# A change to a kernel

A Trainium2 kernel in raw Bass. Each change is traced through the code before it is run; then its result is given, and at the end why.

## The inputs

The reference program's inputs, by name, type and shape:

~~~text
L0_attn_x: float32 [16, 256, 128]
L0_attn_Wq: float32 [128, 128]
L0_attn_Wk: float32 [128, 128]
L0_attn_Wv: float32 [128, 128]
L0_attn_Wbeta: float32 [128, 4]
L0_attn_Wo: float32 [128, 128]
L0_attn_g_norm: float32 [32]
L0_ffn_W_r: float32 [128, 128]
L0_ffn_W_k: float32 [128, 128]
L0_ffn_W_v: float32 [128, 128]
L0_ffn_mu_r: float32 [128]
L0_ffn_mu_k: float32 [128]
L1_attn_Wq: float32 [8, 16, 128, 64]
L1_attn_bq: float32 [8, 16, 64]
L1_attn_Wk: float32 [8, 16, 128, 64]
L1_attn_bk: float32 [8, 16, 64]
L1_attn_Wv: float32 [8, 16, 128, 64]
L1_attn_bv: float32 [8, 16, 64]
L1_attn_Wo: float32 [8, 1024, 128]
L1_attn_bo: float32 [8, 128]
L1_attn_ln1_s: float32 [8, 128]
L1_attn_ln1_b: float32 [8, 128]
L1_attn_W1: float32 [8, 128, 512]
L1_attn_b1: float32 [8, 512]
L1_attn_W2: float32 [8, 512, 128]
L1_attn_b2: float32 [8, 128]
L1_attn_ln2_s: float32 [8, 128]
L1_attn_ln2_b: float32 [8, 128]
L1_ffn_weight: float32 [128, 128]
L1_ffn_ln_gamma: float32 [128]
L1_ffn_ln_beta: float32 [128]
L2_attn_Wq: float32 [128, 128]
L2_attn_bq: float32 [128]
L2_attn_Wk: float32 [128, 128]
L2_attn_bk: float32 [128]
L2_attn_Wv: float32 [128, 128]
L2_attn_bv: float32 [128]
L2_ffn_wi_w: float32 [512, 128]
L2_ffn_wo_w: float32 [128, 512]
L2_ffn_lora_As: float32 [8, 16, 128]
L2_ffn_lora_Bs: float32 [8, 512, 16]
L2_ffn_top_k_indices: int32 [2]
L2_ffn_top_k_values: float32 [2]
L3_attn_Wq: float32 [128, 128]
L3_attn_bq: float32 [128]
L3_attn_Wk: float32 [128, 128]
L3_attn_bk: float32 [128]
L3_attn_Wv: float32 [128, 128]
L3_attn_bv: float32 [128]
L3_attn_Wpos: float32 [128, 128]
L3_attn_Wout: float32 [128, 128]
L3_attn_bout: float32 [128]
L3_attn_u_bias: float32 [16, 8]
L3_attn_v_bias: float32 [16, 8]
L3_attn_ln_gamma: float32 [128]
L3_attn_ln_beta: float32 [128]
L3_ffn_w_gate: float32 [352, 128]
L3_ffn_w_up: float32 [352, 128]
L3_ffn_w_down: float32 [128, 352]
~~~

## The kernel

This version passes the check below. Parts that the changes do not touch are left out, as marked.

~~~python
import math
from contextlib import ExitStack
import concourse.bass as bass
import numpy as np
from concourse import mybir
F32 = mybir.dt.float32
I32 = mybir.dt.int32
BF16 = mybir.dt.bfloat16
ALU = mybir.AluOpType
ACT = mybir.ActivationFunctionType
AX = mybir.AxisListType
P = 128
B, T, D = 16, 256, 128
QT = 4
GT = QT * P
G = B * T // GT
NQ = GT // T
TQ = T // P
C_IDENT = 0
# ... lines 20 to 60 left out
class Ev:
    def __init__(self, sem, per=1, credit=0, base=0):
        self.sem, self.per, self.credit, self.base = sem, per, credit, base
    def wait(self, eng, t, k=None):
        eng.wait_ge(self.sem, t * self.per + ((self.per if k is None else k) + self.credit + self.base))
    def wait_free(self, eng, t, k=None):
        eng.wait_ge(self.sem, t * self.per + ((self.per if k is None else k) + self.base))
    def ended(self, groups):
        return self.base + self.credit + groups * self.per
    def grant(self, eng):
        eng.sem_inc(self.sem, self.credit)
class Step:
    def __init__(self, ev, at):
        self.sem, self.ev, self.at = ev.sem, ev, at
    def wait(self, eng, t, b=None):
        self.ev.wait(eng, t, self.at[(b or len(self.at)) - 1])
def over_groups(eng, parts, gate=None, opening=None):
    most = max(lag for lag, _ in parts)
    first = most + most % 2
    def slot(s):
        if s == most and gate:
            gate()
        for lag, fn in parts:
            if 0 <= s - lag < G:
                fn(s - lag, (s - lag) % 2)
    if opening:
        opening()
    for s in range(first):
        slot(s)
    if most == first and gate:
        gate()
    with eng.Fori(0, (G - first) // 2) as j:
        if opening:
            opening()
        for v in range(2):
            for lag, fn in parts:
# ... lines 97 to 103 stand in the diff
                fn(s - lag, (s - lag) % 2)
    def one_layer(layer, low):
        parts = parts_of(layer)
        opening()
        for s in range(G):
            if s < len(hooks):
                hooks[s](layer)
            slot(parts, s, low, G)
    one_layer(0, 0)
    with eng.Fori(1, layers) as layer:
        one_layer(layer, -G)
    parts = parts_of(layers - 1)
# ... lines 116 to 121 stand in the diff
    with ctx:
        def sb(name, shape, dt=F32):
            return ctx.enter_context(nc.sbuf_tensor(name, shape, dt))
        def sem(name):
            return ctx.enter_context(nc.semaphore(name))
        grants = []
        evs, after_stage = {}, {"a0": "attn0"}
        def ev(name, per=1, credit=0, by=None, after=None):
            old = evs.get(after)
            if old:
                e = Ev(old.sem, per, credit, old.ended(G * stages.count(after_stage[after[:2]])) - credit)
            else:
                e = Ev(sem(name), per, credit)
                if credit:
                    grants.append((by, e))
            evs[name] = e
            return e
        arena = sb("arena", [P, ARENA])
        taken = {}
        def stage_memory(stage):
            def scratch(name, shape):
                size = math.prod(shape[1:])
                at = taken.get(stage, 0)
                taken[stage] = at + size
                assert taken[stage] <= ARENA, (stage, name, taken[stage])
                a = arena[0:shape[0], at:at + size]
# ... lines 148 to 152 left out
        bank = ctx.enter_context(nc.psum_tensor("bank", [P, 8, 512], F32))
        x = sb("x", [P, B * TQ, D])
        table = sb("const_table", [P, C_ALL])
        ident = table[:, C_IDENT:C_IDENT + P]
# ... lines 157 to 163 left out
        def tiles(g):
            return x[:, bass.ds(g * QT, QT), :]
# ... lines 166 to 178 left out
        x_written = ev("x_written", credit=2, by="vector")
        ln_stats = ev("ln_stats", per=2)
        ln_rstd = ev("ln_rstd", per=2)
# ... lines 182 to 184 left out
        def apart(eng):
            eng.sem_inc(passed[eng.engine], 1)
        def second_ln(n, eps, rep, apply_scale=None):
# ... lines 188 to 197 left out
            def rstd_pool(g, u):
                ln2_stats.wait(nc.gpsimd, g + rep * G)
                apart(nc.gpsimd)
                nc.gpsimd.tensor_scalar(rstd2[:, u, :], meanvar2[:, u, :, 1], eps, 1.0, ALU.add, ALU.mult)\
                    .then_inc(ln2_rstd.sem, 1)
                ln2_rstd.wait(nc.gpsimd, g + rep * G, 1)
                nc.gpsimd.tensor_tensor(rstd2[:, u, :], rstd2[:, u, :], neghalf[:, 0:QT], ALU.pow)\
                    .then_inc(ln2_rstd.sem, 1)
            def apply_dve(g, u):
                ln2_rstd.wait(nc.vector, g + rep * G)
# ... lines 208 to 212 left out
            def transpose_pe(g, u):
                ln2_applied.wait(nc.tensor, g + rep * G)
                xt_ready.wait_free(nc.tensor, g + n * G)
                for q in range(QT):
                    last = nc.tensor.transpose(bank[:, u, q * P:(q + 1) * P], zn[:, u, q, :], ident)
                last.then_inc(xt_psum.sem, 1)
            return stats_dve, rstd_pool, apply_dve, transpose_pe
        def ln_steps(n, eps, src=None):
            def t(g):
                return g + n * G
            def stats_dve(g, u):
                if n:
                    x_written.wait(nc.vector, t(g) - G)
# ... lines 226 to 233 left out
            def rstd_pool(g, u):
                ln_stats.wait(nc.gpsimd, t(g))
                apart(nc.gpsimd)
                nc.gpsimd.tensor_scalar(rstd[:, u, :], meanvar[:, u, :, 1], eps, 1.0, ALU.add, ALU.mult)\
                    .then_inc(ln_rstd.sem, 1)
                ln_rstd.wait(nc.gpsimd, t(g), 1)
                nc.gpsimd.tensor_tensor(rstd[:, u, :], rstd[:, u, :], neghalf[:, 0:QT], ALU.pow)\
                    .then_inc(ln_rstd.sem, 1)
            def apply_dve(g, u):
                ln_rstd.wait(nc.vector, t(g))
# ... lines 244 to 248 left out
            def transpose_pe(g, u):
                ln_applied.wait(nc.tensor, t(g))
                xt_ready.wait_free(nc.tensor, t(g))
                for q in range(QT):
                    last = nc.tensor.transpose(bank[:, u, q * P:(q + 1) * P], xn[:, u, q, :], ident)
# ... lines 254 to 264 left out
        def gate(eng, n):
            if n:
                return lambda: x_written.wait(eng, n * G - 1)
# ... lines 268 to 300 left out
        def ffn0(n, rep):
            stats_dve, rstd_pool, apply_dve, transpose_pe, copy_act = ln_steps(n, 1e-5)
# ... lines 303 to 332 left out
            def add_dve(g, u):
# ... lines 334 to 340 left out
                nc.vector.scalar_tensor_tensor(tiles(g), rv, 0.5, tiles(g), ALU.mult, ALU.add)\
                    .then_inc(x_written.sem, 1)
# ... lines 343 to 346 left out
        if used & {"ffn1", "attn3"}:
# ... lines 348 to 352 left out
            ln2_rstd = ev("ln2_rstd", per=2)
            ln2_applied = ev("ln2_applied", credit=2, by="vector")
        if "ffn1" in used:
# ... lines 356 to 377 left out
            def ffn1_weights_dve(dve):
                dve.wait_ge(f1_wall, 1)
                steps = [
# ... lines 381 to 401 left out
        def ffn1(n, rep):
            stats_dve, rstd_pool, apply_dve, _, _ = ln_steps(n, 1e-5)
            stats2_dve, rstd2_pool, apply2_dve, transpose_pe = second_ln(n, 1e-3, ln2_reps[0])
# ... lines 405 to 414 left out
            def scale_dve(dve):
# ... lines 416 to 418 left out
                steps = [
# ... lines 420 to 439 left out
            def product_pe(g, u):
                s = g + rep * G
                f1_quant.wait(nc.tensor, s)
                x_written.wait_free(nc.tensor, g + n * G)
# ... lines 444 to 447 left out
            def add_dve(g, u):
                f1_psum.wait(nc.vector, g + rep * G)
                nc.vector.scalar_tensor_tensor(tiles(g), bank[:, 2 + u, :].rearrange("p (q d) -> p q d", q=QT),
                                               f1_s[:, 4:5], tiles(g), ALU.mult, ALU.add)\
                    .then_inc(x_written.sem, 1)
# ... lines 453 to 518 left out
        def ffn2(n, rep):
            stats_dve, rstd_pool, apply_dve, transpose_pe, copy_act = ln_steps(n, 1e-5)
# ... lines 521 to 536 left out
            def relu_dve(g, u):
                s = g + rep * G
                f2_psum.wait_free(nc.vector, s)
                for f in range(FB2):
# ... lines 541 to 545 left out
                    nc.vector.scalar_tensor_tensor(f2_h[:, u, f, :], f2_a[:, f % 2, :], topv[:, 0:1],
                                                   f2_b[:, f % 2, :], ALU.mult, ALU.add).then_inc(f2_sum.sem, 1)
            def down_pe(g, u):
                s = g + rep * G
                f2_sum.wait(nc.tensor, s)
                x_written.wait_free(nc.tensor, g + n * G)
# ... lines 552 to 557 left out
            def add_dve(g, u):
                f2_psum.wait(nc.vector, g + rep * G)
                nc.vector.scalar_tensor_tensor(tiles(g), bank[:, 6 + u, :].rearrange("p (q d) -> p q d", q=QT),
                                               0.5, tiles(g), ALU.mult, ALU.add).then_inc(x_written.sem, 1)
# ... lines 562 to 586 left out
        if "ffn3" in used:
# ... lines 588 to 622 left out
            def ffn3_weights_dve(dve, first, many):
                for j, (w, rows, cols) in list(enumerate(W_JOBS))[first:first + many]:
                    nb = cols // BLOCK
                    small = a0_prod[0:rows, FF3:FF3 + 2 * nb]
                    steps = fp4_steps(w, w, small[:, 0:nb], small[:, nb:2 * nb], a0_prod[0:rows, 0:cols],
# ... lines 628 to 631 left out
        def ffn3(n, rep):
            stats_dve, rstd_pool, apply_dve, _, copy_act = ln_steps(n, 1e-5)
            def quant_x_dve(g, u):
# ... lines 635 to 637 left out
                steps = fp4_steps(xn[:, u, :, :].rearrange("p q d -> p (q d)"),
# ... lines 639 to 649 left out
            def up_pe(g, u):
                s = g + rep * G
                xt_ready.wait(nc.tensor, g + n * G)
                if n and isinstance(g, int) and g == 0:
                    x_written.wait(nc.tensor, n * G - 1)
# ... lines 655 to 659 left out
            def silu_act(g, u):
                s = g + rep * G
                if n and isinstance(g, int) and g == 0:
                    x_written.wait(nc.scalar, n * G - 1)
# ... lines 664 to 669 left out
            def quant_h_dve(g, u):
# ... lines 671 to 676 left out
                steps = fp4_steps(f3_h[:].rearrange("p q f -> p (q f)"),
# ... lines 678 to 682 left out
            def down_pe(g, u):
# ... lines 684 to 686 left out
                for i, (r0, rows) in enumerate(F3B):
                    f3_copied.wait_free(nc.tensor, s, i + 1)
                    if i == 0:
                        x_written.wait(nc.tensor, t - 1)
# ... lines 691 to 708 left out
            def add_dve(g, u):
                f3_psum.wait(nc.vector, g + rep * G)
                nc.vector.scalar_tensor_tensor(tiles(g), bank[:, 7, :].rearrange("p (q d) -> p q d", q=QT),
                                               0.5, tiles(g), ALU.mult, ALU.add).then_inc(x_written.sem, 1)
# ... lines 713 to 719 left out
        if "attn2" in used:
# ... lines 721 to 755 left out
            def rotated(dst, src):
# ... lines 757 to 759 left out
                nc.vector.tensor_tensor(b[:, :, :, 1], a[:, :, :, 1], a[:, :, :, 0], ALU.add).then_inc(a2_wstep, 1)
# ... lines 761 to 775 left out
        def attn2(n, rep):
            stats_dve, rstd_pool, apply_dve, transpose_pe, copy_act = ln_steps(n, 1e-5)
# ... lines 778 to 791 left out
            def rope_dve(g, u):
                s = g + rep * G
                for i in range(2):
                    a2_proj.wait(nc.vector, s, i + 1)
                    nc.vector.scalar_tensor_tensor(
# ... lines 797 to 799 left out
                        ALU.add, ALU.mult).then_inc(a2_qkr.sem, 1)
# ... lines 801 to 805 left out
            def attend_pe(g, u):
# ... lines 807 to 809 left out
                x_written.wait(nc.tensor, g + n * G - 1)
# ... lines 811 to 832 left out
            def softmax_dve(g, u):
# ... lines 834 to 853 left out
                last.then_inc(x_written.sem, 1)
# ... lines 855 to 872 left out
        if "attn0" in used:
# ... lines 874 to 941 left out
            at = order.index(("i21", 0))
# ... lines 943 to 956 left out
        def attn0(n, rep):
            stats_dve, rstd_pool, apply_dve, transpose_pe, copy_act = ln_steps(n, 1e-5)
# ... lines 959 to 994 left out
            def squares_dve(g):
                a0_kept.wait(nc.vector, g)
                nc.vector.tensor_reduce(a0_rn[:], a0_sq.rearrange("p q (h k) -> p (q h) k", k=DK0),
                                        AX.X, ALU.add).then_inc(a0_ss.sem, 1)
# ... lines 999 to 1053 left out
            def gram_pe(g):
                a0_zq.wait(nc.tensor, g)
                for j in range(QT):
# ... lines 1057 to 1062 left out
                    at = slice(j * P, (j + 1) * P)
                    nc.tensor.matmul(four(bank[:, 3 - j % 2, :]), a0_T[:, g % 3, 1, at], a0_Z[:, :, at],
                                     start=True, stop=True).then_inc(a0_gram.sem, 1)
            def agram_pe(g):
                a0_zk.wait(nc.tensor, g)
                for j in range(QT):
# ... lines 1069 to 1072 left out
                    at = slice(j * P, (j + 1) * P)
# ... lines 1074 to 1291 left out
                                     start=True, stop=True).then_inc(a0_p["S"].sem, 1)
# ... lines 1293 to 1298 left out
                    last.then_inc(a0_c["S"].sem, 1)
# ... lines 1300 to 1303 left out
                    a0_c["S"].wait(nc.tensor, g, b + 1)
# ... lines 1305 to 1343 left out
            def square_out_dve(g):
# ... lines 1345 to 1349 left out
                nc.vector.tensor_reduce(a0_orn[:], by_head(a0_os[:]), AX.X, ALU.add).then_inc(a0_osq.sem, 1)
# ... lines 1351 to 1363 left out
            def out_turn_pe(g):
                a0_onorm.wait(nc.tensor, g)
                if g >= 1:
                    x_written.wait(nc.tensor, g - 1 + n * G)
# ... lines 1368 to 1381 left out
            def add_dve(g):
                a0_out.wait(nc.vector, g)
                nc.vector.tensor_tensor(tiles(g), bank[:, 1 - g % 2, :].rearrange("p (q d) -> p q d", q=QT), tiles(g),
                                        ALU.add).then_inc(x_written.sem, 1)
# ... lines 1386 to 1395 left out
            def turns_pe():
                nc.tensor.wait_ge(f3_wstep, FP4_STEPS * len(W_JOBS))
                for i, (src, _) in enumerate(turns[FIRST_TURNS:]):
# ... lines 1399 to 1401 left out
                    nc.tensor.transpose(bank[0:cols, 4 + i % 4, 0:rows], src, ident[0:rows, 0:rows])\
# ... lines 1403 to 1424 left out
            def program_pe(e):
                if n:
                    x_written.wait(e, n * G - 1)
# ... lines 1428 to 1454 left out
            def clear_pool():
                x_written.wait(nc.gpsimd, n * G - 1)
# ... lines 1457 to 1459 left out
            def program_pool(e):
                over_slots([(0, with_parity(rstd_pool)), (0, at_first(clear_pool)), (4, out_pool), (1, unit_pool), (1, values_pool),
# ... lines 1462 to 1468 left out
        NL1, HK1, F1 = 8, 1024, 512
        NB1, NF1 = HK1 // P, F1 // P
        if "attn1" in used:
            scratch = stage_memory("attn1")
            w1p = {k: scratch(f"w1p{k}", [P, HK1]) for k in "kqv"}
# ... lines 1474 to 1483 left out
            for i, k in enumerate(("bo", "ln1_s", "ln1_b", "b2", "ln2_s", "ln2_b")):
                loads.append((rows_d[i * NL1:(i + 1) * NL1, :], A[f"L1_attn_{k}"]))
# ... lines 1486 to 1492 left out
            zT = scratch("zT", [P, B * T])
            a1_ek = scratch("a1_ek", [P, 4, GT])
            a1_eq = scratch("a1_eq", [P, 4, GT])
            a1_kf = scratch("a1_kf", [P, 4, GT])
            a1_qf = scratch("a1_qf", [P, 4, GT])
# ... lines 1498 to 1500 left out
            a1_z = scratch("a1_z", [P, 4, GT])
            a1_att = scratch("a1_att", [P, 4, GT])
            a1_h = scratch("a1_h", [P, NF1, GT])
            a1_r = scratch("a1_r", [P, 2, GT])
            a1_x1 = scratch("a1_x1", [P, 2, GT])
            a1_st = scratch("a1_st", [P, 2, QT, 6])
            a1_mv = scratch("a1_mv", [P, 2, QT, 2])
# ... lines 1508 to 1514 stand in the diff
            a1_bias_qkv, a1_bias_y = sem("a1_bias_qkv"), sem("a1_bias_y")
            a1_bias_h, a1_bias_h2 = sem("a1_bias_h"), sem("a1_bias_h2")
            a1_bias_own = sem("a1_bias_own")
            NP1 = 3 * NB1
            a1_proj = ev("a1_proj", per=NP1)
            a1_read = {"k": ev("a1_k_read", per=NB1, credit=NB1, by="scalar"),
# ... lines 1521 to 1533 left out
            a1_h_act = ev("a1_h_act", per=NF1)
            a1_h2_psum = ev("a1_h2_psum", credit=1, by="tensor")
            a1_h2_act = ev("a1_h2_act", credit=2, by="scalar")
            a1_zt = ev("a1_zt", credit=G, by="scalar")
            a1_x1d = ev("a1_x1d")
            lns = []
            for i in (1, 2):
# ... lines 1541 to 1548 stand in the diff
            stats_dve, rstd_pool, apply_dve, transpose_pe, _ = ln_steps(n, 1e-5)
            seqs = lambda a: [a[..., b * T:(b + 1) * T] for b in range(NQ)]
            def zT_of(g):
                if isinstance(g, int):
                    g = g % G
                return zT[:, bass.ds(g * GT, GT)]
            def first_act(g, u):
                xt_psum.wait(nc.scalar, g + n * G)
                apart(nc.scalar)
                nc.scalar.activation(zT_of(g), bank[:, 0, :], ACT.Copy).then_inc(xt_ready.sem, 1)
            def weights_sync(sp):
                def one_layer(layer):
                    one = lambda k: A[f"L1_attn_{k}"][bass.ds(layer, 1)]
                    first = isinstance(layer, int)
                    H = HK1 // 2
                    for half, done in enumerate((a1_half0, a1_half1)):
                        if not first:
                            a1_proj.wait(sp, layer * G - 1, NP1 // 2 * (half + 1))
                        for k in "kqv":
# ... lines 1568 to 1580 left out
                if n:
                    x_written.wait(sp, n * G - 1)
                one_layer(0)
                with sp.Fori(1, NL1) as layer:
                    one_layer(layer)
            def first_turn_pe(g, u):
# ... lines 1587 to 1591 left out
                for q in range(QT):
                    last = nc.tensor.transpose(bank[:, 0, q * P:(q + 1) * P], xn[:, u, q, :], ident)
                last.then_inc(xt_psum.sem, 1)
            def steps(layer):
                first_layer = isinstance(layer, int) and layer == 0
                def turn(g):
                    return layer * G + g
                def proj_pe(i, which="kqv"):
                    def fn(g, u):
                        t = turn(g)
                        if i == 0:
                            a1_zt.wait_free(nc.tensor, t)
                            if first_layer:
                                xt_ready.wait(nc.tensor, n * G + g)
                        if i % 4 == 0 and isinstance(g, int):
                            nc.tensor.wait_ge((a1_half0, a1_half1)[i // 4], 48 * (layer + 1))
                        for k in which:
                            m = 3 * i + "kqv".index(k)
                            old = m - 5 if m >= 5 else m + NP1 - 4 if m < 4 else NP1 - 5
                            a1_read["kqv"[old % 3]].wait(nc.tensor, t if m >= 5 else t - 1, old // 3 + 1)
                            nc.tensor.matmul(bank[:, RING1[m % 5], :], w1p[k][:, i * P:(i + 1) * P], zT_of(g),
# ... lines 1613 to 1626 left out
                def weights_of(g):
                    return layer if isinstance(g, int) and g < 0 else layer + 1
                def before_all(g, back):
                    return isinstance(layer, int) and layer == 0 and isinstance(g, int) and g < back
                def h_pe(blocks):
                    def fn(g, u):
                        t = turn(g)
                        for i in blocks:
# ... lines 1635 to 1641 left out
                            if i == 2:
                                if isinstance(g, int) and g == G - 1:
# ... lines 1644 to 1651 left out
                def h2_pe(i):
                    def fn(g, u):
# ... lines 1654 to 1657 left out
                        one = nc.tensor.matmul(bank[:, 1, :], w1b[:, i, :], a1_h[:, i, :],
# ... lines 1659 to 1662 left out
                def turn_in_pe(i):
                    def fn(g, u):
                        t = turn(g)
                        lns[i]["in"].wait(nc.tensor, t)
                        if i == 0:
                            a1_zt.wait(nc.tensor, t - 2)
                            if first_layer and g + 2 < G:
                                xt_ready.wait(nc.tensor, n * G + g + 2)
                        elif not (isinstance(g, int) and g == G - 1):
                            a1_h_act.wait(nc.tensor, t + 1, 1)
                        for q in range(QT):
                            last = nc.tensor.transpose(bank[:, 0, q * P:(q + 1) * P], a1_r[:, i, q * P:(q + 1) * P],
                                                       ident)
                        last.then_inc(lns[i]["turned"].sem, 1)
                    return fn
                def turn_back_pe(i):
                    def fn(g, u):
                        lns[i]["applied"].wait(nc.tensor, turn(g))
                        for q in range(QT):
                            last = nc.tensor.transpose(bank[:, 0, q * P:(q + 1) * P], a1_xn[:, i, q, :], ident)
                        last.then_inc(lns[i]["back"].sem, 1)
                    return fn
                def exp_act(i):
                    def fn(g, u):
# ... lines 1687 to 1689 left out
                        a1_read["v"].wait(nc.scalar, t, i - 3)
                        nc.scalar.activation(a1_ek[:, i % 4, :], k, ACT.Exp, bias=bqk[:, 0, i:i + 1])
                        nc.scalar.activation(a1_kf[:, i % 4, :], k, ACT.Relu, bias=bqk[:, 0, i:i + 1])\
                            .then_inc(a1_read["k"].sem, 1)
# ... lines 1694 to 1732 left out
                def back_act(i):
                    def fn(g, u):
# ... lines 1735 to 1740 left out
                        else:
                            apart(nc.scalar)
                            nc.scalar.activation(zT_of(g), bank[:, 0, :], ACT.Identity, bias=bd1[:, 5:6],
                                                 scale=bd1[:, 4:5]).then_inc(a1_zt.sem, 1)
                    return fn
                def feature_dve(i):
                    def fn(g, u):
                        t = turn(g)
                        b = [bank[:, RING1[(3 * i + j) % 5], :] for j in range(3)]
                        a1_read["k"].wait(nc.vector, t, i + 1)
# ... lines 1751 to 1760 left out
                        nc.vector.scalar_tensor_tensor(a1_qf[:, i % 4, :], b[1], bq1[:, i:i + 1],
                                                       a1_eq[:, i % 4, :], ALU.add, ALU.max)\
                            .then_inc(a1_read["q"].sem, 1)
# ... lines 1764 to 1771 left out
                        last.then_inc(a1_read["v"].sem, 1)
                    return fn
                def ratio_pool(i):
                    def fn(g, u):
                        t = turn(g)
                        a1_read["v"].wait(nc.gpsimd, t, i + 1)
# ... lines 1778 to 1815 left out
                def query_pool(i):
                    def fn(g, u):
                        t = turn(g)
                        a1_read["q"].wait(nc.gpsimd, t, i + 1)
                        apart(nc.gpsimd)
                        for a, b in zip(seqs(a1_qf[:, i % 4, :]), range(NQ)):
                            last = nc.gpsimd.tensor_scalar(a, a, 1.0, a1_ksum[:, i % 4, b:b + 1], ALU.add, ALU.mult)
                        last.then_inc(a1_qfd.sem, 1)
                    return fn
                def residual_pool(i):
                    def fn(g, u):
                        t = turn(g)
                        if i == 0:
                            a1_y_act.wait(nc.gpsimd, t)
                            nc.gpsimd.tensor_tensor(a1_r[:, 0, :], a1_r[:, 0, :], zT_of(g), ALU.add)\
                                .then_inc(lns[0]["in"].sem, 1)
                        else:
                            a1_h2_act.wait(nc.gpsimd, t)
                            nc.gpsimd.tensor_tensor(a1_r[:, 1, :], a1_r[:, 1, :], a1_x1[:, u, :], ALU.add)\
                                .then_inc(lns[1]["in"].sem, 1)
                    return fn
                def norm_rstd_pool(i):
                    def fn(g, u):
# ... lines 1839 to 1842 left out
                        nc.gpsimd.tensor_scalar(a1_rs[:, i, :], a1_mv[:, i, :, 1], 1e-6, 1.0, ALU.add, ALU.mult)\
# ... lines 1844 to 1854 left out
                for w in range(NB1):
                    pe.append((0, proj_pe(w, "kq" if w == 5 else "kqv")))
# ... lines 1857 to 1906 left out
                    of(pool, query_pool, w)
                    of(pool, ratio_pool, w)
                    if w == 0:
                        pool.append((2, norm_rstd_pool(0)))
                    if w == 2 and first_layer:
                        pool.append((-2, rstd_pool))
                    if w == 4:
# ... lines 1914 to 1939 stand in the diff
                first_act(0, 0)
                def per_d(first, many, layer):
                    return cols_d[:].rearrange("p (k l) -> p k l", l=NL1)[:, first:first + many, bass.ds(layer, 1)]\
                        .rearrange("p k l -> p (k l)")
                def bias_qkv(layer):
                    if not isinstance(layer, int):
                        a1_qexp.wait(e, layer * G - 1)
                        apart(e)
                    nc.scalar.activation(bqk[:].rearrange("p j b -> p j b"),
                                         cols_qk[:].rearrange("p (j l b) -> p j l b", j=2, l=NL1)
# ... lines 1950 to 1953 left out
                def bias_y(layer):
                    if not isinstance(layer, int):
# ... lines 1956 to 1960 left out
                def bias_h(layer):
                    if not isinstance(layer, int):
# ... lines 1963 to 1966 left out
                    nc.scalar.activation(b11[:], cols_v1[:, bass.ds(NL1 * NB1 + layer * NF1, NF1)], ACT.Copy)\
# ... lines 1968 to 1970 left out
                def bias_h2(layer):
                    if not isinstance(layer, int):
                        a1_zt.wait(e, layer * G - 1)
# ... lines 1974 to 1977 left out
                over_layers(e, NL1, lambda layer: steps(layer)[1], [bias_qkv, bias_y, bias_h, bias_h2],
                            lambda: nc.scalar.preload_act_table_set("natural_log_exp_and_others"))
            def program_dve(e):
                for step in (stats_dve, apply_dve):
                    for g in range(2):
                        step(g, g)
                def bias_qv(layer):
                    if not isinstance(layer, int):
                        a1_read["q"].wait(e, layer * G - 1)
                        a1_read["v"].wait(e, layer * G - 1)
# ... lines 1988 to 2001 stand in the diff
            programs["vector"].append(program_dve)
            programs["gpsimd"].append(program_pool)
        H3, DH3, ST, NS3 = 16, 8, 32, 4
        SPLITS = 3
        KP3 = SPLITS * SPLITS * DH3
        KA3 = KP3 + SPLITS
        if "attn3" in used:
# ... lines 2009 to 2011 left out
            by_channel = lambda a: a.rearrange("(h d) c -> d h c", d=DH3)
# ... lines 2013 to 2026 left out
            SC3 = DH3 ** -0.5
# ... lines 2028 to 2038 left out
            a3_qkp = half_scratch("a3_qkp", [P, NQ, 2, H3, T])
            a3_v = scratch("a3_v", [P, NQ, TQ, H3, ST])
# ... lines 2041 to 2060 left out
            a3_cleared = sem("a3_cleared")
# ... lines 2062 to 2087 left out
            def attn3_shift_dve(dve):
                nc.vector.tensor_tensor(b3[:, 0:1], bcol3[:, 0:1], bcol3[:, 2:3], ALU.add)
# ... lines 2090 to 2124 left out
            def by_split(part, width):
                rows = part.rearrange("j (d h) t -> (j d) h t", d=DH3).rearrange("r h t -> r (h t)")
                return rows.unsqueeze(0).to_broadcast([SPLITS, SPLITS * DH3, H3 * width])
            def by_other(part, width):
                rows = part.rearrange("(d h) t -> d (h t)", d=DH3)
                return rows.unsqueeze(0).to_broadcast([SPLITS, DH3, H3 * width])
# ... lines 2131 to 2145 left out
        def attn3(n, rep):
            stats_dve, rstd_pool, apply_dve, _, _ = ln_steps(n, 1e-5)
            stats2_dve, rstd2_pool, apply2_dve, transpose_pe = second_ln(n, 1e-5, ln2_reps[0])
            ln2_reps[0] += 1
            QQ, KK = 0, 1
# ... lines 2151 to 2156 left out
            def proj_pe(b):
                def fn(g, u):
# ... lines 2159 to 2162 left out
                    else:
                        x_written.wait(nc.tensor, g + n * G - 2)
# ... lines 2165 to 2184 left out
            def rest_dve(b, ks):
                def fn(g, u):
                    s = g + rep * G
                    a3_x1.wait(nc.vector, s, 2 * (b + 1))
                    for k in ks:
                        a3_x3.wait_free(nc.vector, s, 2 * b + k + 1)
                        nc.vector.scalar_tensor_tensor(a3_rest[:, k, :], cols(k), b3[:, k:k + 1], a3_split[:, k, 0, :],
                                                       ALU.add, ALU.subtract).then_inc(a3_r1.sem, 1)
                return fn
            def split_pool(b, k):
                def fn(g, u):
                    s = g + rep * G
                    at = 2 * b + k + 1
                    a3_r1.wait(nc.gpsimd, s, at)
                    apart(nc.gpsimd)
                    nc.gpsimd.tensor_copy(a3_split[:, k, 1, :], a3_rest[:, k, :]).then_inc(a3_x2.sem, 1)
                    a3_x2.wait(nc.gpsimd, s, at)
# ... lines 2202 to 2204 left out
            def pack_sync(b):
                def fn(g, u):
                    s = g + rep * G
                    a3_s.wait(nc.sync, s - 1, H3 * (b + 1))
                    a3_x3.wait(nc.sync, s, 2 * b + QQ + 1)
                    nc.sync.dma_start(packed_dram[b, QQ].rearrange("i p t -> p i t"), a3_split[:, QQ, :, :])\
                        .then_inc(a3_kept[QQ].sem, 16)
                    a3_kept[QQ].wait(nc.sync, s, 16 * (b + 1))
                    packed = a3_qkp[:, b, QQ, :, :].rearrange("r h t -> r (h t)")
                    for i in range(SPLITS):
                        at = i * SPLITS * DH3
                        nc.sync.dma_start(packed[at:at + SPLITS * DH3], by_other(packed_dram[b, QQ, i], T))\
# ... lines 2217 to 2227 left out
            def keys_in_act(b):
                def fn(g, u):
                    s = g + rep * G
                    a3_kept[KK].wait(nc.scalar, s, 16 * (b + 1))
                    apart(nc.scalar)
                    packed = a3_qkp[:, b, KK, :, :].rearrange("r h t -> r (h t)")
                    nc.scalar.dma_start(packed[0:KP3], by_split(packed_dram[b, KK], T)).then_inc(a3_packed[b], 16)
                return fn
            def values_act(b):
# ... lines 2237 to 2242 stand in the diff
                        .then_inc(a3_vc.sem, 1)
                return fn
            def rot_pe(w):
                b, h = w // H3, w % H3
                def fn(g, u):
                    s = g + rep * G
# ... lines 2249 to 2251 left out
                    q = a3_qkp[0:KA3, b, QQ, h, :]
# ... lines 2253 to 2265 left out
            def rot_pool(w):
                def fn(g, u):
# ... lines 2268 to 2270 left out
                    nc.gpsimd.tensor_tensor(a3_R[:, w % 4, :], a3_m[:, w % 2, 0:T], a3_m[:, w % 2, T:2 * T], ALU.add)\
                        .then_inc(a3_rot.sem, 1)
                return fn
            def scores_pe(w):
                b, h = w // H3, w % H3
                def fn(g, u):
# ... lines 2277 to 2279 left out
                    for i in range(TQ):
# ... lines 2281 to 2283 left out
                        last = nc.tensor.matmul(dst, a3_qkp[0:KP3, b, QQ, h, i * P:(i + 1) * P],
                                                a3_qkp[0:KP3, b, KK, h, :], start=False, stop=True)
# ... lines 2286 to 2304 left out
            def turn_pe(w):
                def fn(g, u):
# ... lines 2307 to 2309 left out
                    for j in range(TQ):
                        for i in range(TQ):
                            last = nc.tensor.transpose(bank[:, 2, j * T + i * P:j * T + (i + 1) * P],
                                                       a3_p[:, w % 4, i, j * P:(j + 1) * P], ident)
# ... lines 2314 to 2323 left out
            def pv_pe(w):
                b, h = w // H3, w % H3
                def fn(g, u):
# ... lines 2327 to 2331 left out
                    for j in range(TQ):
                        for k in range(4):
                            at = k * ST
                            one = nc.tensor.matmul(bank[at:at + ST, 3, 0:T], a3_v[:, b, j, h + k, :],
# ... lines 2336 to 2349 left out
            def back_pe(b):
                def fn(g, u):
                    s = g + rep * G
                    a3_ctx.wait(nc.tensor, s, NS3 * (b + 1))
                    if not (isinstance(g, int) and g == G - 1):
                        a3_vc.wait(nc.tensor, s + 1, b + 1)
                        a3_r1.wait(nc.tensor, s + 1, 2 * (b + 1))
                    for j in range(TQ):
                        for i in range(NS3):
                            last = nc.tensor.transpose(tail_home(u, b, j)[:, i * P:(i + 1) * P],
                                                       a3_cT[:, b, i, j * P:(j + 1) * P], ident)
                        last.then_inc(a3_back.sem, 1)
                return fn
            def norm_dve(b):
                def fn(g, u):
                    s = g + rep * G
                    strips = lambda j: tail_home(u, b, j).rearrange("p (h k) -> p h k", k=ST)
                    for j in range(TQ):
                        a3_back.wait(nc.vector, s, b * TQ + j + 1)
                        last = nc.vector.reciprocal(a3_inv[:, j, :], strips(j)[:, :, DH3:DH3 + 1]
# ... lines 2370 to 2372 left out
                    for j in range(TQ):
                        last = nc.vector.tensor_tensor(a3_cn[:, j, :].rearrange("p (h k) -> p h k", k=DH3),
                                                       strips(j)[:, :, 0:DH3],
                                                       a3_inv[:, j, :].unsqueeze(2).to_broadcast([P, H3, DH3]),
# ... lines 2377 to 2379 left out
            def again_pe(b):
                def fn(g, u):
                    s = g + rep * G
                    a3_normed.wait(nc.tensor, s, b + 1)
                    for j in range(TQ):
                        last = nc.tensor.transpose(home(u, b, tail=True)[:, j * P:(j + 1) * P], a3_cn[:, j, :], ident)
# ... lines 2386 to 2402 left out
                                                start=False, stop=(j == TQ - 1))
                    last.then_inc(a3_out.sem, 1)
                return fn
            def add_dve(b):
                def fn(g, u):
                    a3_out.wait(nc.vector, g + rep * G, b + 1)
                    at = x[:, bass.ds(g * QT + b * TQ, TQ), :]
# ... lines 2410 to 2415 stand in the diff
            for w in range(U3):
                b, v = w // H3, w % H3
                ahead, behind = (1 - b, (b + 1) % NQ), (2 - b, (b + 1) % NQ)
                of(pe, scores_pe, w)
                of(pe, rot_pe, w + 2)
                if v == 0:
                    pe.append((ahead[0], proj_pe(ahead[1])))
# ... lines 2423 to 2435 left out
                if v == 2:
                    dve.append((ahead[0], rest_dve(ahead[1], (QQ, KK))))
# ... lines 2438 to 2441 left out
                for at, fn in ((4, stats_dve), (6, apply_dve), (8, stats2_dve), (11, apply2_dve)):
                    if w == at:
# ... lines 2444 to 2448 left out
                if v == 1:
                    act.append((ahead[0], first_act(ahead[1], (QQ, KK))))
# ... lines 2451 to 2455 left out
                    act.append((ahead[0], keys_in_act(ahead[1])))
                if v == 10:
                    act.append((behind[0], again_act(behind[1])))
                if w == 14:
                    act.append((0, affine_act))
                of(pool, rot_pool, w + 2)
# ... lines 2462 to 2483 stand in the diff
                e.wait_ge(a3_w, 1)
                over_groups(e, dve)
            def program_pe(e):
                e.wait_ge(a3_pos_loaded, 16 * 4)
                over_groups(e, pe)
            def program_sync(e):
# ... lines 2490 to 2497 left out
        ln2_reps = [0]
# ... lines 2499 to 2505 left out
        def grant(eng, name):
            for by, e in grants:
                if by == name:
                    e.grant(eng)
        with nc.Block() as block:
            @block.sync
            def _(sp):
# ... lines 2513 to 2521 left out
                x_written.wait(sp, len(stages) * G - 1)
# ... lines 2523 to 2525 left out
            def _(pe):
# ... lines 2527 to 2529 left out
                for i, (src, _) in enumerate(turns[:FIRST_TURNS]):
# ... lines 2531 to 2533 left out
                    nc.tensor.transpose(bank[0:cols, i % 2, 0:rows], src, ident[0:rows, 0:rows]).then_inc(turned, 1)
# ... lines 2535 to 2538 left out
            def _(dve):
# ... lines 2540 to 2543 left out
                nc.vector.tensor_scalar(mu1[:], mu[:], -1.0, 1.0, ALU.mult, ALU.add).then_inc(mu1_done, 1)
# ... lines 2545 to 2586 left out
~~~

## The check

Each version is built for the chip and then run in the instruction-level simulator with its race detector on. The run must end, and the outputs must be finite and agree with the reference within bounds. A version can fail by a data race, a semaphore race, a deadlock, NaN or inf, wrong values, a read of memory that it has not written, or a refusal by the build. The simulator fills memory that was never written with NaN and refuses most reads of bytes that still belong to an earlier tile.

## Change 1, to the kernel above

~~~diff
--- before.py
+++ after.py
@@ -97,7 +97,7 @@
                 fn(2 * j + (first + v - lag), (first + v - lag) % 2)
     for s in range(G, G + most):
         slot(s)
-def over_layers(eng, layers, parts_of, hooks, opening=lambda: None):
+def over_layers(eng, layers, parts_of, hooks, opening=lambda: None, drained=lambda k: None):
     def slot(parts, s, low, high):
         for lag, fn in parts:
             if low <= s - lag < high:
@@ -116,6 +116,7 @@
     opening()
     for s in range(G, G + 3):
         slot(parts, s, 0, G)
+        drained(s - G)
 STAGES = ("ffn0", "attn0", "ffn0", "ffn1", "attn1", "ffn1", "ffn2", "attn2", "ffn2", "ffn3", "attn3", "ffn3")
 def macaron(nc, A, out, stages=STAGES):
     ctx = ExitStack()
@@ -1508,7 +1509,6 @@
             a1_rs = scratch("a1_rs", [P, 2, QT])
             a1_nm = scratch("a1_nm", [P, 2, QT])
             a1_xn = scratch("a1_xn", [P, 2, QT, D])
-            a1_fin = a1_h[:, 0:2, :]
             a1_half0, a1_half1 = sem("a1_half0"), sem("a1_half1")
             a1_wo_loaded = sem("a1_wo_loaded")
             a1_w1_loaded, a1_w2_loaded = sem("a1_w1_loaded"), sem("a1_w2_loaded")
@@ -1541,8 +1541,7 @@
                 lns.append({k: ev(f"a1_ln{i}_{k}", per={"stats": 2, "rstd": 3}.get(k, 1),
                                   credit=i if k == "in" else 0, by="gpsimd") for k in
                             ("in", "turned", "stats", "rstd", "applied", "back")})
-            a1_f_copied = ev("a1_f_copied", credit=2, by="gpsimd")
-            a1_f_turned = ev("a1_f_turned", credit=2, by="tensor")
+            a1_f_turned = ev("a1_f_turned")
             RING1 = (2, 3, 4, 5, 7)
             HBANK = (0, 1, 6, 1)
         def attn1(n, rep):
@@ -1914,26 +1913,29 @@
                         pool += [(3, residual_pool(1)), (1, residual_pool(0)), (3, norm_rstd_pool(1))]
                 return pe, act, dve, pool
             NO_HOOKS = [lambda layer: None] * 4
-            def fin_pool(g, u):
-                a1_f_turned.wait_free(nc.gpsimd, g)
-                nc.gpsimd.tensor_copy(a1_fin[:, u, :], zT_of(g)).then_inc(a1_f_copied.sem, 1)
-            def fin_pe(g, u):
-                a1_f_copied.wait(nc.tensor, g)
-                x_written.wait_free(nc.tensor, g + n * G)
-                for q in range(QT):
-                    last = nc.tensor.transpose(bank[:, 2 + u, q * P:(q + 1) * P], a1_fin[:, u, q * P:(q + 1) * P],
-                                               ident)
-                last.then_inc(a1_f_turned.sem, 1)
-            def fin_dve(g, u):
-                a1_f_turned.wait(nc.vector, g)
-                nc.vector.tensor_tensor(tiles(g), bank[:, 2 + u, :].rearrange("p (q d) -> p q d", q=QT), tiles(g),
-                                        ALU.add).then_inc(x_written.sem, 1)
+            FIN_GROUPS = (range(0, 4), range(4, 6), range(6, G))
+            def fin_pe(k):
+                last_pass = NL1 * G - 1
+                for name in "kqv":
+                    a1_read[name].wait(nc.tensor, last_pass)
+                for g in FIN_GROUPS[k]:
+                    a1_zt.wait(nc.tensor, (NL1 - 1) * G + g)
+                    if g >= 4:
+                        x_written.wait(nc.tensor, g - 4 + n * G)
+                    for q in range(QT):
+                        at = g * GT + q * P
+                        last = nc.tensor.transpose(bank[:, 2 + g % 4, q * P:(q + 1) * P], zT[:, at:at + P], ident)
+                    last.then_inc(a1_f_turned.sem, 1)
+            def fin_dve(k):
+                for g in FIN_GROUPS[k]:
+                    a1_f_turned.wait(nc.vector, g)
+                    nc.vector.tensor_tensor(tiles(g), bank[:, 2 + g % 4, :].rearrange("p (q d) -> p q d", q=QT),
+                                            tiles(g), ALU.add).then_inc(x_written.sem, 1)
             def program_pe(e):
                 first_turn_pe(0, 0)
                 if n:
                     x_written.wait(e, n * G - 1)
-                over_layers(e, NL1, lambda layer: steps(layer)[0], NO_HOOKS)
-                over_groups(e, [(0, fin_pe)])
+                over_layers(e, NL1, lambda layer: steps(layer)[0], NO_HOOKS, drained=fin_pe)
             def program_act(e):
                 if n:
                     x_written.wait(e, n * G - 1)
@@ -1988,14 +1990,11 @@
                     nc.vector.tensor_copy(bq1[:], cols_qk[:, bass.ds((NL1 + layer) * NB1, NB1)])
                     nc.vector.tensor_copy(bv1[:], cols_v1[:, bass.ds(layer * NB1, NB1)]).then_inc(a1_bias_own, 1)
                     e.wait_ge(a1_bias_own, layer + 1)
-                over_layers(e, NL1, lambda layer: steps(layer)[2], [bias_qv])
-                over_groups(e, [(0, fin_dve)])
+                over_layers(e, NL1, lambda layer: steps(layer)[2], [bias_qv], drained=fin_dve)
             def program_pool(e):
                 for g in range(2):
                     rstd_pool(g, g)
                 over_layers(e, NL1, lambda layer: steps(layer)[3], NO_HOOKS)
-                a1_zt.wait(e, NL1 * G - 1)
-                over_groups(e, [(0, fin_pool)])
             programs["sync"].append(weights_sync)
             programs["tensor"].append(program_pe)
             programs["scalar"].append(program_act)
@@ -2237,6 +2236,8 @@
                 def fn(g, u):
                     s = g + rep * G
                     a3_v_psum.wait(nc.scalar, s, b + 1)
+                    if isinstance(g, int) and g == 0 and b == 0:
+                        nc.scalar.wait_ge(a3_cleared, 3 * rep + 3)
                     a3_pv.wait(nc.scalar, s - 1, H3 * (b + 1))
                     nc.scalar.activation(a3_v[:, b, :, :, 0:DH3].rearrange("p q h k -> p (q h) k"),
                                          home(u, b)[:, 0:TQ * D].rearrange("p (n k) -> p n k", k=DH3), ACT.Copy)\
@@ -2410,6 +2411,17 @@
                     nc.vector.tensor_tensor(at, bank[:, 5, 0:T].rearrange("p (q d) -> p q d", q=TQ), at, ALU.add)\
                         .then_inc(x_written.sem if b else a3_half.sem, 1)
                 return fn
+            def clear_values_pool(g, u):
+                if isinstance(g, int) and g == 0:
+                    x_written.wait(nc.gpsimd, n * G - 1)
+                    nc.gpsimd.memset(a3_v[:], 0.0).then_inc(a3_cleared, 1)
+            def clear_ones_pool(g, u):
+                if isinstance(g, int) and g == 0:
+                    for b in range(NQ):
+                        last = nc.gpsimd.memset(a3_qkp[64:P, b, QQ, :, :], 1.0)
+                    last.then_inc(a3_cleared, 1)
+                    nc.gpsimd.wait_ge(a3_cleared, 3 * rep + 2)
+                    nc.gpsimd.memset(a3_v[:, :, :, :, DH3:DH3 + 1], 1.0).then_inc(a3_cleared, 1)
             pe, dve, act, pool = [], [], [], []
             def of(parts, fn, w):
                 parts.append((1 - w // U3, fn(w % U3)))
@@ -2462,22 +2474,12 @@
                 if v in (3, 4):
                     pool.append((ahead[0], split_pool(ahead[1], v - 3)))
                 if w == 5:
-                    pool.append((0, rstd_pool))
+                    pool += [(0, rstd_pool), (0, clear_values_pool)]
                 if w == 9:
-                    pool.append((0, rstd2_pool))
+                    pool += [(0, rstd2_pool), (0, clear_ones_pool)]
             def program_pool(e):
-                if n:
-                    x_written.wait(e, n * G - 1)
-                nc.gpsimd.memset(a3_v[:], 0.0).then_inc(a3_cleared, 1)
-                e.wait_ge(a3_cleared, 3 * rep + 1)
-                for b in range(NQ):
-                    last = nc.gpsimd.memset(a3_qkp[64:P, b, QQ, :, :], 1.0)
-                last.then_inc(a3_cleared, 1)
-                e.wait_ge(a3_cleared, 3 * rep + 2)
-                nc.gpsimd.memset(a3_v[:, :, :, :, DH3:DH3 + 1], 1.0).then_inc(a3_cleared, 1)
                 over_groups(e, pool)
             def program_act(e):
-                e.wait_ge(a3_cleared, 3 * rep + 3)
                 e.wait_ge(a3_w, 1)
                 over_groups(e, act)
             def program_dve(e):
~~~

### Trace

**Step 1. The hunks.**
- H1, H2: `over_layers` gains `drained`, called as `drained(s - G)` after each drain slot `s = G..G+2`.
- H3: removes `a1_fin`, an alias of `a1_h`.
- H4: removes `a1_f_copied`; `a1_f_turned` loses its credit of 2.
- H5: `fin_pool` removed; `fin_pe(k)` transposes `zT` directly into banks `2 + g % 4`; `fin_dve(k)` adds them into `x`. Touches `a1_read`, `a1_zt`, `x_written`, `a1_f_turned`.
- H6: DVE passes `drained=fin_dve`; Pool drops `a1_zt.wait(e, NL1 * G - 1)` and `fin_pool`.
- H7: `values_act` waits `a3_cleared >= 3*rep+3` at g = 0, b = 0.
- H8: `clear_values_pool`, `clear_ones_pool`: memsets of `a3_v` and `a3_qkp[64:P]`.
- H9: the clears become lag-0 parts at w = 5 and 9; the opening memsets and ACT's opening `a3_cleared` wait go.

**Step 2. Constants.** G = 16·256/512 = 8, NQ = 2, NL1 = 8, NB1 = 8. attn1 is stage n = 4, attn3 n = 10, each with rep = 0. `FIN_GROUPS` = {0..3}, {4,5}, {6,7}, after slots 8, 9, 10.

**Step 3. `fin_pe` thresholds.** `a1_read[name].wait(nc.tensor, 63)` is 63·8 + 8 + credit 8 = 520 for "k": the grant plus all 64·8 reads. So every projection reader of banks `RING1 = (2,3,4,5,7)` has finished before banks 2–5 are rewritten; the credits of "q" and "v" are left out, and `wait` adds whatever they are. `a1_zt.wait((NL1-1)*G+g)` = 56 + g + 1 + 8 = 65 + g: `back_act(1)` of the last layer's group g has written `zT_of(g)`. For g = 7 that is 72, the final value. `zT[:, at:at+P]` at g = 7, q = 3 spans 3968..4096, in bounds, fp32 SBUF, a static slice.

**Step 4. Bank reuse.** g = 4 reuses bank 2 behind `x_written.wait(g - 4 + n*G)` = 32 + 1 + 2 = 35. Stages 0–3 leave 2 + 32 = 34, so 35 is `fin_dve` of g = 0. For g = 7 the value is 38, `fin_dve` of g = 3, bank 5. Correct pairing. `a1_f_turned.wait(g)` = g + 1 matches the transposes' increments in order.

**Step 5. Can the new waits close a cycle?** The deepest lag is 3 (`(3, residual_pool(1))`, `(3, norm_rstd_pool(1))`), so group g finishes in slot g + 3. After slot 8 PE needs `zT` of groups 0–3, done by slot 6; after slot 9, groups 4–5, done by slot 8; after slot 10, groups 6–7, done in slots 9 and 10. The ACT lag of `back_act(1)` is left out; the three drain slots bound it to slot 10, where PE has already issued all its parts. Projections are lag 0, read in slot 7 or just after. DVE's `fin_dve(k)` needs only PE's slot and `fin_pe(k)`, and PE's slot needs DVE parts that precede `fin_dve(k)`. No cycle forms from the printed lines. Whether drain-slot matmuls other than projections use banks 2–5 is left out; `HBANK = (0,1,6,1)` and banks 0, 1 are the printed ones.

**Step 6. The dropped Pool wait.** Later stages reuse the arena. `x_written` at the end of attn1 follows `fin_dve` of g = 7, after `a1_zt` = 72, after `back_act(1)` of group 7, after `norm_rstd_pool(1)` of group 7, Pool's last listed part. The stage end still covers Pool.

**Step 7. `a3_cleared` counting on Pool.** `over_groups` runs slot 0 with integer g = 0, since PE, ACT and Pool carry lags up to 2, so `first` = 2 and the `isinstance` tests fire once. At w = 5 Pool waits `x_written >= 79+1+2 = 82` (end of stage 9), then memsets `a3_v`, +1. At w = 9 two memsets of `a3_qkp[64:P]`, +1, then `wait_ge(a3_cleared, 2)`, then the ones column, +1. The value 2 needs both earlier increments, so the ones write follows the zero fill. The intermediate wait for value 1 is gone, but nobody waits for 1. The `a3_qkp` memsets sit behind the `x_written` wait in queue order, so the previous stage's scratch is free.

**Step 8. Does H7 fire?** `ahead = (1 - b, (b + 1) % NQ)`: b = 0 gives lag 1 with sequence 1, b = 1 gives lag 0 with sequence 0. `values_act(0)` thus runs with lag 0, g = 0 in slot 0, at some w ≥ 16, after Pool's w = 5 and 9 parts. `rstd2_pool` at w = 9 needs DVE stats and no ACT work past w = 16. The wait for 3 is met, and `values_act(1)` follows on the same queue, so `a3_v` is ordered.

**Step 9. What else hung on ACT's removed wait?** `e.wait_ge(a3_cleared, 3*rep+3)` stood before all ACT parts, including `first_act` and `keys_in_act`. The memset writes partitions 64..127 of `a3_qkp[:, b, QQ]`. `pack_sync` writes `packed[at:at + 24]` for `at` = 0, 24, 48, up to partition 72 (KP3 = 3·3·8 = 72). Partitions 64..71 are written by both, and the DMA must land last. Does an order remain? The DMA follows `a3_x3.wait(nc.sync, s, 2*b+QQ+1)`. `a3_x3` belongs to the split chain: `split_pool` runs on Pool with `ahead[0]`, so for sequence 0, g = 0 at w = 19, in slot 0, after `clear_ones_pool` at w = 9. That part contains `wait_ge(a3_cleared, 2)`, which is completion of both `a3_qkp` memsets (the increment rides on the last, same partitions and cores). `split_pool` is issued after that wait, and its `a3_x2` wait and the following line (left out, 2202–2204, inside `split_pool`) precede `a3_x3`. The DMA is ordered after the memset, which closes the suspicion.

**Step 10. Readers of rows 72..74.** `rot_pe` reads `a3_qkp[0:KA3, b, QQ, h, :]`, KA3 = 75, rows 72–74 being the ones. It must already wait on the packed DMA, which follows the memset by step 9. Its wait lines are left out.

**Step 11. Scratch writes before the stage gate.** ACT formerly inherited `x_written >= 82` through `a3_cleared`, and Pool held it from the start. Now ACT's slot-0 parts before `values_act(0)` are `affine_act` (w = 14) and `first_act(0)` (w = 17, writes `a3_split`). Both depend on `apply2_dve`, behind `rstd2_pool` at w = 9, which Pool issues after the `x_written` wait at w = 5 and which increments `ln2_rstd` afterwards. The gate passes transitively. `rstd_pool` at w = 5 now precedes the gate, but `rstd` and `meanvar` are shared LN buffers guarded by `ln_stats`, as in every other stage. Can the gate deadlock? Stage 9's last adds precede attn3's parts on DVE, and Pool has finished its stage-9 work.

**Step 12. Weighing.** Every removed wait has a replacement chain: banks 2–5 by `a1_read` and `x_written`, `zT` by `a1_zt`, the clears by `a3_cleared >= 2` and the w = 5 gate. The riskiest new access is the overlap of the memset and the pack DMA on partitions 64..71, closed by `nc.gpsimd.wait_ge(a3_cleared, 3 * rep + 2)` ahead of `split_pool`. Residual doubt lies in unprinted drain-slot bank use in attn1. The forecast is a pass.

Verdict before the run: it passes the check (chance of passing: 77 in 100).

### Result

The version failed with a data race.

~~~text
RaceCondition: Serialization hazard (Pool instruction with Q7 core 4 writing SBUF partitions 64-79 then Pool instruction with Q7 core 0 writing SBUF partitions 64-79): the earlier instruction is Pool instruction #2484 and engine Pool is only synchronized with Pool instructions through #2483 when the current instruction issues; two Q7 cores both reading, or both writing, the same 16 SBUF partitions at the same time can corrupt data and hang the Pool engine (seen on trn2 hardware). Make the Pool engine wait for the earlier instruction's completion before it issues the current one.
Earlier instruction:
I-26710 :  PL TensorTensor wait:S[ln2_rstd]>=33 out=[dt.float32@rstd2_set:[[8, 128], [1, 4]]] in=[dt.float32@rstd2_set:[[8, 128], [1, 4]], dt.float32@const_table_set+1793:[[1842, 128], [1, 4]]] op=AluOpType.pow  update:S[ln2_rstd]++1
Current instruction:
I-26711 :  PL Memset out=[dt.bfloat16@arena_set+3616768:[[56512, 64], [1, 4096]]] mode=Const constant=16256 
~~~

## Trying a fix

The message names two adjacent Pool instructions: the `ALU.pow` of `rstd2_pool`, #2484, which waits for `ln2_rstd` >= 33 and raises it to 34, and the first memset of `a3_qkp[64:P]` in `clear_ones_pool`. The pow starts at partition 0, so core 4 writes partitions 64-79. The memset starts at 64, so core 0 writes them. The wait for 33 proves only the preceding `tensor_scalar`, #2483. The change appended `clear_ones_pool` straight after `rstd2_pool` at w == 9 and dropped the wait for `3 * rep + 1`. That old wait would cover only the memset at w == 5. The repair needs completion of the pow: 34, which is (0 + 2·8)·2 + 2, because attn3 is the third user of the second norm. Its `rep` of 0 is the wrong count. The ones memset of `a3_v`, back at partition 0, already waits for `3 * rep + 2`.

~~~diff
--- before.py
+++ after.py
@@ -2416,6 +2416,8 @@
                     x_written.wait(nc.gpsimd, n * G - 1)
                     nc.gpsimd.memset(a3_v[:], 0.0).then_inc(a3_cleared, 1)
+            ln2_at = (ln2_reps[0] - 1) * G
             def clear_ones_pool(g, u):
                 if isinstance(g, int) and g == 0:
+                    ln2_rstd.wait(nc.gpsimd, g + ln2_at)
                     for b in range(NQ):
                         last = nc.gpsimd.memset(a3_qkp[64:P, b, QQ, :, :], 1.0)
~~~

`ln2_at` is taken after `ln2_reps[0] += 1`, so it is 16 and the wait asks for 34. Pool itself issues both increments before it, so the wait cannot deadlock, and it covers #2484 and the earlier memset of `a3_v`. Later increments of `ln2_rstd` come after it in Pool's order. What remains is a second fault hidden so far, likely in left-out users of `a3_cleared` or in ACT's and sync's early parts. A pass is more likely than not. Chance of passing: 82 in 100.

The patched version passed the check.

The pass confirms that waiting for 34 removes the reported hazard and that no second fault was hidden behind it; the patched version was not run on a chip. The patch cures the fault: Pool now waits for the pow itself. It keeps the clears at w = 5 and w = 9 and gives up only the overlap between the pow and the first memset of `a3_qkp`.

## Why change 1 failed

Two Q7 cores must not both read, or both write, the same 16 partitions at once, even in different tensors; the rule comes from the message. In the passing kernel, `e.wait_ge(a3_cleared, 3 * rep + 1)` waited for the Pool instruction directly before this memset.

The Trainium skill, "GPSIMD Engine Reference", says consecutive Pool instructions are no barrier between cores. On trn2 the conflict has been seen to corrupt data and hang the engine, as the message says; whether the cores meet depends on timing, and the failing version was not run on a chip.

The trace in hindsight. Step 7 went wrong: "The intermediate wait for value 1 is gone, but nobody waits for 1." It treated `e.wait_ge(a3_cleared, 3 * rep + 1)` as counting only. That wait stood between a memset of `a3_v[:]` and one of `a3_qkp[64:P]`. These share no bytes, so data did not explain it; the change of start partition did.

No step looked at the memset's new predecessor on Pool. Step 9 considered cores only between the two `a3_qkp` memsets, and step 12's "Every removed wait has a replacement chain" did not cover the pow.

Step 7's "lags up to 2" is not printed for Pool; lag 1 also gives `first` = 2. The counts 520, 72, 35, 38 and 82 recount correctly. The trace named no second fault, and the run of the patched version showed none.

To carry over. When a Pool compute instruction is moved, compare the start partitions of its operands with those of its new neighbours in Pool's order, before and after it. Where they differ so that two cores would both read, or both write, the same 16 partitions, check that Pool waits for the completion of the earlier instruction before it issues the later one, even where the two touch different tensors. Before a same-engine wait on Pool is dropped, find which pair of instructions it separated.
